# A change to a kernel

A Trainium2 kernel in Tile. Each change is traced through the code before it is run; then its result is given, and at the end why.

## The inputs

From the reference program:

~~~python
kernel_name = 'mk_adj_preln_d2_adj_64_eb52b3'
_drawn_inputs = setup_inputs
def setup_inputs(seed: int = 0):
    np.random.seed(seed)
    _w = jnp.asarray
    def _rec_inputs():
        import jax
        import jax.numpy as jnp
        _gk = jax.random.key(seed)
        x = -0.006082 + 1.001 * jax.random.normal(jax.random.fold_in(_gk, 1), (128, 128, 64), jnp.float32)
        _a = jax.random.bernoulli(jax.random.fold_in(_gk, 2), 0.0625, (128, 128, 128))
        _a = jnp.logical_or(_a, jnp.swapaxes(_a, -1, -2))
        _a = jnp.logical_or(_a, jnp.eye(128, dtype=bool))
        _af = _a.astype(jnp.float32)
        _af = _af * jax.random.uniform(jax.random.fold_in(_gk, 3), (128, 128, 128), jnp.float32, 0.05, 4.42607)
        adj = _af
        return x, adj
    x, adj = _rec_inputs()
    def _L0_gnn_setup():
        import jax, jax.numpy as jnp
        import numpy as np
        key = jax.random.key(seed)
        ks = jax.random.split(key, 6)
        B, N, F, H, O = (2, 512, 64, 192, 64)
        x = jax.random.normal(ks[0], (B, N, F), dtype=jnp.float32)
        adj = jax.random.normal(ks[1], (B, N, N), dtype=jnp.float32)
        W1 = jax.random.normal(ks[2], (2 * F, H), dtype=jnp.float32) * (1.0 / np.sqrt(2 * F))
        b1 = jax.random.normal(ks[3], (H,), dtype=jnp.float32) * 0.02
        W2 = jax.random.normal(ks[4], (H, O), dtype=jnp.float32) * (1.0 / np.sqrt(H))
        b2 = jax.random.normal(ks[5], (O,), dtype=jnp.float32) * 0.02
        return {'x': x, 'adj': adj, 'W1': W1, 'b1': b1, 'W2': W2, 'b2': b2}
    _L0_gnn_all = _L0_gnn_setup()
    _L0_gnn_in = {k: v for k, v in _L0_gnn_all.items() if k in ('W1', 'b1', 'W2', 'b2', )}
    del _L0_gnn_all
    def _L1_gnn_setup():
        import jax, jax.numpy as jnp
        import numpy as np
        B, N, F_IN, F_OUT = (32, 2048, 64, 64)
        key = jax.random.key(seed)
        k1, k2, k3 = jax.random.split(key, 3)
        vertices = jax.random.normal(k1, (B, N, F_IN), dtype=jnp.float32)
        g_mat = jax.random.uniform(k2, (B, N, N), dtype=jnp.float32)
        W = jax.random.normal(k3, (F_OUT, F_IN), dtype=jnp.float32) * (1.0 / np.sqrt(F_IN))
        return {'vertices': vertices, 'g_mat': g_mat, 'W': W}
    _L1_gnn_all = _L1_gnn_setup()
    _L1_gnn_in = {k: v for k, v in _L1_gnn_all.items() if k in ('W', )}
    del _L1_gnn_all
    return {
        "x": x,
        "adj": adj,
        "L0_gnn_W1": _L0_gnn_in["W1"],
        "L0_gnn_b1": _L0_gnn_in["b1"],
        "L0_gnn_W2": _L0_gnn_in["W2"],
        "L0_gnn_b2": _L0_gnn_in["b2"],
        "L1_gnn_W": _L1_gnn_in["W"],
    }
def setup_inputs(seed=0):
    import zlib
    import numpy as np
    out = dict(_drawn_inputs(seed))
    spreads = {}
    factors = {}
    for name, (base, spread) in spreads.items():
        noise = np.random.default_rng([zlib.crc32(name.encode()), seed]).standard_normal(out[name].shape)
        drawn = base * np.exp(spread * noise) if base else spread * noise
        out[name] = jnp.asarray(drawn.astype(out[name].dtype))
    for name, factor in factors.items():
        out[name] = (out[name] * factor).astype(out[name].dtype)
    return out
~~~

## The kernel

This version passes the check below. Parts that the changes do not touch are left out, as marked.

~~~python
from contextlib import ExitStack
import concourse.bass as bass
import concourse.tile as tile
from concourse import mybir
from concourse.masks import make_identity
# ... lines 6 to 11 stand in the diff
AX = mybir.AxisListType
PSUM = bass.MemoryType.PSUM
BIG = 128.0
def dense_path(tc, x, adj, W1, b1, W2, b2, W, out):
    nc = tc.nc
    B, N, F = x.shape
    H = W1.shape[1]
    O = W2.shape[1]
    P = 128
    HC = H // 2
    NJ = 4
    EPS = 1e-5
    with ExitStack() as ctx:
        const = ctx.enter_context(tc.tile_pool(name="dconst", bufs=1))
        work = ctx.enter_context(tc.tile_pool(name="dwork", bufs=2))
        ps = ctx.enter_context(tc.tile_pool(name="dps", bufs=2, space=PSUM))
        ident = const.tile([P, P], F32, tag="dident", name="dident")
        make_identity(nc, ident)
        eps = const.tile([P, 1], F32, tag="deps", name="deps")
        nc.gpsimd.memset(eps, EPS)
        wa = const.tile([F, H], F32, tag="dwa", name="dwa")
        wb = const.tile([F, H], F32, tag="dwb", name="dwb")
        w2 = const.tile([HC, 2, O], F32, tag="dw2", name="dw2")
        b1c = const.tile([HC, 2], F32, tag="db1", name="db1")
        b2s = const.tile([P, O], F32, tag="db2", name="db2")
        wl = const.tile([O, F], F32, tag="dwl", name="dwl")
        wlt = const.tile([F, O], F32, tag="dwlt", name="dwlt")
        nc.sync.dma_start(wa, W1[0:F, :])
        nc.sync.dma_start(wb, W1[F : 2 * F, :])
        nc.sync.dma_start(w2, W2.rearrange("(c h) o -> h c o", h=HC))
        nc.sync.dma_start(b1c, b1.rearrange("(c h) -> h c", h=HC))
        nc.sync.dma_start(b2s, b2.unsqueeze(0).to_broadcast([P, O]))
        nc.sync.dma_start(wl, W)
        pw = ps.tile([F, O], F32, tag="dsm", name="dpw")
        nc.tensor.transpose(pw, wl, ident[0:O, 0:O])
        nc.vector.tensor_copy(wlt, pw)
        def norm(src, tag):
            sm = work.tile([P, 1], F32, tag="dsmm", name=f"dsm{tag}")
            nc.vector.tensor_reduce(sm, src, AX.X, ALU.add)
# ... lines 51 to 65 left out
        with tc.For_i(0, B, 1) as b:
# ... lines 67 to 84 left out
            for c in range(2):
# ... lines 86 to 97 left out
                hm.append(work.tile([HC, N], F32, tag=f"dhm{c}", name=f"dhm{c}"))
            for jb in range(N // NJ):
# ... lines 100 to 109 left out
                js = slice(jb * NJ, (jb + 1) * NJ)
# ... lines 111 to 140 left out
def kernel_body(
# ... lines 142 to 145 left out
    W1: bass.AP,
    b1: bass.AP,
# ... lines 148 to 151 left out
):
    nc = tc.nc
    def mm(*args, **kw):
        return tc.keep_in_program_order(nc.tensor.matmul(*args, **kw))
    def tp(*args, **kw):
        return tc.keep_in_program_order(nc.tensor.transpose(*args, **kw))
    class Engine:
        held = True
        def __init__(self, engine):
            self.engine = engine
        def __getattr__(self, name):
            f = getattr(self.engine, name)
            def call(*args, **kw):
                ins = f(*args, **kw)
                return tc.keep_in_program_order(ins) if Engine.held else ins
            return call
    vec, act, pool, sp = (Engine(e) for e in (nc.vector, nc.scalar, nc.gpsimd, nc.sync))
    B, N, F = x.shape
    H = W1.shape[1]
    O = W2.shape[1]
    P = 128
    G = 4
    NG = B // G
    D = 6
    E = 128
    Q = 4
    QN = N // Q
    JH = 64
# ... lines 180 to 186 stand in the diff
    ovf = flag.tile([P, G], F32, tag="ovf", name="ovf")
    vec.memset(ovf, 0.0)
    ovi = flag.tile([1, 1], I32, tag="ovi", name="ovi")
    with ExitStack() as main:
        const = main.enter_context(tc.tile_pool(name="const", bufs=1))
        loads = main.enter_context(tc.tile_pool(name="loads", bufs=2))
        grp = main.enter_context(tc.tile_pool(name="grp", bufs=2))
        one = main.enter_context(tc.tile_pool(name="one", bufs=1))
        tmp = main.enter_context(tc.tile_pool(name="tmp", bufs=2))
        ps_g = main.enter_context(tc.tile_pool(name="ps_g", bufs=3, space=PSUM))
        ps_m = main.enter_context(tc.tile_pool(name="ps_m", bufs=2, space=PSUM))
        def gtile(name):
            return ps_g.tile([P, 2, 512], F32, tag="g", name=name)
        def mtile(name):
            return ps_m.tile([P, 512], F32, tag="m", name=name)
        eps = const.tile([P, 1], F32, tag="eps", name="eps")
        pool.memset(eps, EPS)
        first = const.tile([P, 1], F32, tag="first", name="first")
        act.activation(first, eps, AF.Sqrt)
        w2bd = const.tile([P, 2, O], F32, tag="w2bd", name="w2bd")
        vec.memset(w2bd, 0.0)
        wl1 = const.tile([P, P], F32, tag="wl1", name="wl1")
        vec.memset(wl1, 0.0)
        ident = const.tile([P, P], F32, tag="ident", name="ident")
        make_identity(nc, ident)
        id64 = const.tile([P, 4], F32, tag="id64", name="id64")
        vec.tensor_tensor(id64, ident[:, 0:4], ident[:, F : F + 4], ALU.add)
        ones = const.tile([P, P], F32, tag="ones", name="ones")
        pool.memset(ones, 1.0)
        oneb = const.tile([P, P], BF16, tag="oneb", name="oneb")
        vec.memset(oneb, 1.0)
        upper = const.tile([P, P], F32, tag="upper", name="upper")
        pool.affine_select(
            upper, ones, pattern=[[1, P]], base=0, channel_multiplier=-1,
            compare_op=ALU.is_gt, fill=0.0,
# ... lines 222 to 258 stand in the diff
        w2a = const.tile([C0, O], F32, tag="w2a", name="w2a")
        w2h = const.tile([C0, O], F32, tag="w2h", name="w2h")
        wl1t = const.tile([P, P], F32, tag="wl1t", name="wl1t")
        b2s = const.tile([P, O], F32, tag="b2s", name="b2s")
        b1c = const.tile([P, 1], F32, tag="b1c", name="b1c")
        bias = const.tile([P, H + O], F32, tag="bias", name="bias")
# ... lines 265 to 278 stand in the diff
                sp.dma_start(w2bd[s, p, :], W2[C0:H, :])
                sp.dma_start(wl1[s, s], W)
        b1x = tmp.tile([P, P], F32, tag="qj", name="b1x", bufs=1)
        wT = one.tile([P, P], F32, tag="wT", name="wT")
        def weights_a():
            vec.tensor_scalar(w2h, w2a, 0.5, None, ALU.mult)
            vec.tensor_copy(b1x, b1c.to_broadcast([P, P]))
        def weights_b():
# ... lines 287 to 297 stand in the diff
        def weights_c(pc):
            left = bias
            for i in range(3):
                pt = one.tile([P, H + O], BF16, tag=f"bp{i}", name=f"bp{i}")
                vec.tensor_copy(pt, left)
                if i == 0:
                    vec.tensor_scalar(biasp, pt, id64[:, i : i + 1], None, ALU.mult)
                    vec.tensor_copy(wp[:, 2 * H : 2 * H + O], pc[:, 0:O])
                else:
                    vec.scalar_tensor_tensor(
                        biasp, pt, id64[:, i : i + 1], biasp, ALU.mult, ALU.add
                    )
                if i < 2:
                    nxt = one.tile([P, H + O], F32, tag=f"br{i}", name=f"br{i}")
                    vec.tensor_tensor(nxt, left, pt, ALU.subtract)
                    left = nxt
        def weights_d():
            pl = mtile("pl")
# ... lines 316 to 321 stand in the diff
            return t.unsqueeze(axis).to_broadcast(shape)
        def norm_a(src, u):
            st = tmp.tile([P, G, 6], F32, tag="st", name=f"st{u}")
            mv = tmp.tile([P, G, 2], F32, tag="mv", name=f"mv{u}")
            for b in range(G):
                vec.bn_stats(st[:, b, :], src[:, b, :])
            for b in range(G):
                vec.bn_aggr(mv[:, b, :], st[:, b, :])
            return mv
        def norm_b(src, mv, to, u):
            sd = tmp.tile([P, G], F32, tag="sd", name=f"sd{u}")
            sq = act.activation(sd, mv[:, :, 1], AF.Sqrt, bias=eps)
            if u == "a1":
                tc.keep_in_program_order(sq)
            rs = tmp.tile([P, G], F32, tag="rs", name=f"rs{u}")
            vec.reciprocal(rs, sd)
            mr = tmp.tile([P, G], F32, tag="mr", name=f"mr{u}")
            vec.scalar_tensor_tensor(mr, mv[:, :, 0], -1.0, rs, ALU.mult, ALU.mult)
            for b in range(G):
                act.activation(
                    to(b), src[:, b, :], AF.Relu, bias=mr[:, b : b + 1], scale=rs[:, b : b + 1]
                )
        def load(g):
            d = groups[g] = {}
            d["x"] = loads.tile([P, G, F], F32, tag="x", name=f"x{g}", bufs=3)
            sp.dma_start(d["x"], x[g * G : (g + 1) * G].rearrange("b n f -> n b f"))
            d["adj"] = loads.tile([P, G, N], F32, tag="adj", name=f"adj{g}")
            sp.dma_start(d["adj"], adj[g * G : (g + 1) * G].rearrange("b j k -> j b k"))
        def pre_adj(g):
            d = groups[g]
            pt = mtile(f"pt{g}")
            for b in range(G):
                tp(pt[:, b * N : (b + 1) * N], d["adj"][:, b, :], ident)
            d["adjT"] = grp.tile([P, G, N], F32, tag="adjT", name=f"adjT{g}", bufs=3)
# ... lines 356 to 362 stand in the diff
        def pre_norm(g):
            d = groups[g]
            d["h"] = tmp.tile([P, 2, 2, F], F32, tag="h", name=f"h{g}", bufs=1)
            norm_b(d["x"], d["mv"], lambda b: d["h"][:, b % 2, b // 2, :], f"a{g}")
        def pre_rank(g):
            d = groups[g]
            pq = mtile(f"pq{g}")
            mm(
                pq, triq, d["maskT"].rearrange("k b j -> k (b j)"), start=True, stop=True
            )
            d["qs"] = grp.tile([P, G, N], BF16, tag="qs", name=f"qs{g}")
            qf = d["qs"].rearrange("k b j -> k (b j)")
            act.activation(qf, pq, AF.Copy)
            d["ov"] = grp.tile([P, G, N], BF16, tag="ov", name=f"ov{g}")
            vec.tensor_scalar(d["ov"], d["qs"], float(D) + BIG, None, ALU.is_ge)
# ... lines 378 to 417 stand in the diff
            for r in range(2):
                tp(
                    ph[:, r * N : (r + 1) * N],
                    d["h"][:, r].rearrange("n p f -> n (p f)"),
                    ident,
                )
            d["hT"] = tmp.tile([P, 2, N], F32, tag="hT", name=f"hT{g}", bufs=1)
            act.activation(
                d["hT"].rearrange("p r n -> p (r n)"), ph[:, 0 : 2 * N], AF.Copy
            )
        def pre_count(g):
            d = groups[g]
# ... lines 430 to 445 stand in the diff
                d["half"], pd[:, G : 2 * G], -0.5, 0.5, ALU.mult, ALU.add
            )
            d["nb"] = tmp.tile([P, G], BF16, tag="nb", name=f"nb{g}")
            vec.tensor_copy(d["nb"], pd[:, G : 2 * G])
# ... lines 450 to 456 stand in the diff
            for p in range(2):
                s = slice(p * F, (p + 1) * F)
                mm(
                    pp[:, p, 0 : 2 * H + O], d["hT"][s, r], wp[s, :],
                    start=True, stop=False, skip_group_check=True,
                )
            for p in range(2):
                s = slice(p * F, (p + 1) * F)
                mm(
                    pp[:, p, H : 2 * H + O], oneb[s, :], biasp[s, :],
# ... lines 467 to 521 stand in the diff
            mm(pv[:, 0:G], upb, d["nb"], start=True, stop=True)
            mm(pv[:, G : 2 * G], oneb, d["nb"], start=True, stop=True)
            vec.tensor_tensor(ovf, ovf, pv[:, G : 2 * G], ALU.max)
            mid = tmp.tile([P, G], F32, tag="mid", name=f"mid{g}")
            vec.tensor_tensor(mid, d["half"], pv[:, 0:G], ALU.subtract)
            d["et"] = tmp.tile([P, G, E], F32, tag="et", name=f"et{g}", bufs=1)
            for b in range(G):
                act.activation(d["et"][:, b, :], iov, AF.Abs, bias=mid[:, b : b + 1])
        def pre_place(g):
            d = groups[g]
            pj = mtile(f"pj{g}")
            for b in range(G):
                mm(
                    pj[:, b * N : (b + 1) * N], d["ov"][:, b, :], trib,
                    start=b == 0, stop=False, skip_group_check=True,
                )
            mm(
# ... lines 539 to 545 stand in the diff
            for b in range(G):
# ... lines 547 to 560 stand in the diff
        def pre_edge_d(g):
            d = groups[g]
            pg = mtile(f"pgq{g}")
            for b in range(G):
                mm(
# ... lines 566 to 572 stand in the diff
        def edge_x(g, r):
            d = groups[g]
            if r == 0:
                d["X"] = grp.tile([P, G, H], F32, tag="X", name=f"X{g}", bufs=1)
            px = mtile(f"px{g}_{r}")
# ... lines 578 to 591 stand in the diff
            for p in range(2):
                bs = slice(2 * p, 2 * p + 2)
                pool.tensor_tensor(
                    d["hs"][:, bs], d["hm0"][:, 0, bs], d["hm0"][:, 1, bs], ALU.add
                )
        def edge_sum(g):
            d = groups[g]
            ph = mtile(f"pe0{g}")
            for b in range(G):
# ... lines 601 to 610 stand in the diff
                d["u0"], ph.rearrange("h (b j) -> h b j", b=G), d["hs"], ALU.add
            )
        def edge_sum1(g):
            d = groups[g]
            ph = mtile(f"pe1{g}")
            for i, (l, m) in enumerate((("X", "RT"), ("z", None))):
                for b in (0, 2, 1, 3):
                    p, r = b // 2, b % 2
                    mm(
                        ph[p * C1 : (p + 1) * C1, r * N : (r + 1) * N], d[l][:, b, C0:H],
                        d[m][:, b, :] if m else mident, start=i + r == 0, stop=i == 1,
                        skip_group_check=True,
                    )
            d["u1"] = tmp.tile([P, 2, N], F32, tag="u1", name=f"u1{g}", bufs=1)
            vec.tensor_tensor(
                d["u1"], ph[:, 0 : 2 * N].rearrange("h (r j) -> h r j", r=2), d["hm1"], ALU.add
            )
        def post0(g):
            d = groups[g]
            py = mtile(f"py{g}")
            d["py"] = py
            for p in range(2):
                s = slice(p * O, (p + 1) * O)
                mm(
                    py[s, 0 : 2 * N], w2h,
                    d["u0"][:, 2 * p : 2 * p + 2].rearrange("h r j -> h (r j)"),
                    start=True, stop=False, skip_group_check=True,
                )
            w = w2bd.rearrange("h p o -> h (p o)")
            mm(
                py[:, 0 : 2 * N], w, d["u1"].rearrange("h r j -> h (r j)"),
                start=False, stop=True, skip_group_check=True,
            )
            d["ys"] = tmp.tile([P, 2, N], F32, tag="ys", name=f"ys{g}", bufs=1)
            act.activation(
                d["ys"].rearrange("p r j -> p (r j)"), py[:, 0 : 2 * N], AF.Copy
            )
        def post1(g):
            d = groups[g]
            pt = mtile(f"pty{g}")
            for r in range(2):
                tp(pt[:, r * N : (r + 1) * N], d["ys"][:, r], ident)
            d["x1"] = grp.tile([P, G, F], F32, tag="x1", name=f"x1{g}")
            vec.tensor_tensor(
# ... lines 655 to 657 left out
                ALU.add,
            )
            d["mv"] = norm_a(d["x1"], f"b{g}")
        def post2(g):
            d = groups[g]
            d["h2"] = tmp.tile([P, G, F], F32, tag="h2", name=f"h2{g}", bufs=1)
            norm_b(d["x1"], d["mv"], lambda b: d["h2"][:, b, :], f"b{g}")
        def post3(g):
            d = groups[g]
            pg = mtile(f"pga{g}")
            for b in (0, 2, 1, 3):
                p, r = b // 2, b % 2
                mm(
                    pg[p * F : (p + 1) * F, r * N : (r + 1) * N], d["h2"][:, b], d["adjT"][:, b],
                    start=True, stop=True,
                )
            d["agg"] = tmp.tile([P, 2, N], F32, tag="agg", name=f"agg{g}", bufs=1)
            act.activation(
                d["agg"].rearrange("p r n -> p (r n)"), pg[:, 0 : 2 * N], AF.Copy
            )
        def post4(g):
            d = groups.pop(g)
            po = mtile(f"po{g}")
            por = po[:, 0 : G * O].rearrange("j (p r o) -> j r p o", p=2, r=2)
            for r in range(2):
                mm(por[:, r], d["agg"][:, r], wl1t, start=True, stop=True)
            ot = tmp.tile([P, G, O], F32, tag="ot", name=f"ot{g}", bufs=1)
            vec.tensor_tensor(
                ot, po[:, 0 : G * O].rearrange("j (b o) -> j b o", b=G), d["x1"], ALU.add
# ... lines 687 to 805 stand in the diff
        weights_a()
        pre_adj(0)
        pre_norm(0)
        pc = weights_b()
# ... lines 810 to 852 stand in the diff
        for t in range(T):
            pieces(BEHIND, t, NG - 1)
        om = one.tile([P, 1], F32, tag="om", name="om")
        vec.tensor_reduce(om, ovf, AX.X, ALU.max)
        vec.tensor_scalar(ovi, om[0:1, :], float(E), None, ALU.is_gt)
    over = nc.values_load(ovi[0:1, 0:1], min_val=0, max_val=1)
    with tc.If(over > 0):
        dense_path(tc, x, adj, W1, b1, W2, b2, W, out)
_INS = ["x", "adj", "L0_gnn_W1", "L0_gnn_b1", "L0_gnn_W2", "L0_gnn_b2", "L1_gnn_W"]
_OUTS = [((128, 128, 64), "float32")]
def kernel(**inputs):
# ... lines 864 to 869 left out
    arrays, args = {}, []
    for name in _INS:
        a = _np.ascontiguousarray(inputs[name])
        arrays[f"in_{name}_dram"] = a
        args.append(nc.dram_tensor(f"in_{name}_dram", a.shape, _mybir.dt.from_np(a.dtype), kind="ExternalInput").ap())
    for i, (shape, dtype) in enumerate(_OUTS):
        dt = _mybir.dt.from_np(_np.dtype(dtype))
        args.append(nc.dram_tensor(f"out_{i}_dram", shape, dt, kind="ExternalOutput").ap())
    with _tile.TileContext(nc) as tc:
        kernel_body(tc, *args)
    r = _run(nc, [arrays], core_ids=[0])
    got = tuple(r.results[0][f"out_{i}_dram"] for i in range(len(_OUTS)))
    return got[0]
~~~

## The check

Each version is built for the chip and then run in the instruction-level simulator with its race detector on. The run must end, and the outputs must be finite and agree with the reference within bounds. A version can fail by a data race, a semaphore race, a deadlock, NaN or inf, wrong values, a read of memory that it has not written, or a refusal by the build. The simulator fills memory that was never written with NaN and refuses most reads of bytes that still belong to an earlier tile. Tile gives a tile its slot at its first write; tiles of one tag take their slots in the order in which the code first writes them, while other ready work may be reordered; a deadlock over slots is found when the kernel is built.

## Change 1, to the kernel above

~~~diff
--- before.py
+++ after.py
@@ -6,6 +6,7 @@
 from concourse._compat import with_exitstack
 F32 = mybir.dt.float32
 BF16 = mybir.dt.bfloat16
+F32R = mybir.dt.float32r
 I32 = mybir.dt.int32
 AF = mybir.ActivationFunctionType
 ALU = mybir.AluOpType
@@ -180,7 +181,8 @@
     ND = D * JH
     C0 = 128
     C1 = H - C0
-    K3 = 3 * QN
+    CA = 2 * H + C1
+    CW = CA + 2 * H
     EPS = 1e-5
     assert N == P and F == 64 and O == F and C1 == 64 and B == NG * G
     flag = ctx.enter_context(tc.tile_pool(name="flag", bufs=1))
@@ -222,37 +224,31 @@
         )
         trib = const.tile([P, P], BF16, tag="trib", name="trib")
         vec.scalar_tensor_tensor(trib, ident, BIG, upper, ALU.mult, ALU.add)
-        triq = const.tile([P, P], BF16, tag="triq", name="triq")
-        vec.memset(triq, 0.0)
+        triq = const.tile([P, P], F32R, tag="triq", name="triq")
+        vec.memset(triq.bitcast(F32), 0.0)
         for q in range(Q):
             s = slice(q * QN, (q + 1) * QN)
             vec.tensor_copy(triq[s, s], trib[s, s])
-        triq3 = tmp.tile([P, Q, 3, QN], BF16, tag="u0", name="triq3", bufs=1)
-        for part in range(3):
-            vec.tensor_copy(
-                triq3[:, :, part], triq.rearrange("p (q j) -> p q j", q=Q)
-            )
         iov = const.tile([P, E], F32, tag="iov", name="iov")
         pool.iota(
             iov, pattern=[[1, E]], base=0, channel_multiplier=0,
             allow_small_or_imprecise_dtypes=True,
         )
-        rks = const.tile([P, D, G * N], BF16, tag="rks", name="rks")
-        for i in range(D):
-            pool.memset(rks[:, i], float(i) + BIG)
         mident = const.tile([P, P], F32, tag="mident", name="mident")
-        identb = const.tile([P, P], BF16, tag="identb", name="identb")
+        identr = const.tile([P, P], F32R, tag="identr", name="identr")
+        oner = const.tile([P, 2], F32R, tag="oner", name="oner")
         id32 = const.tile([P, QN], F32, tag="id32", name="id32")
-        id3 = const.tile([P, QN], BF16, tag="id3", name="id3")
+        id32r = const.tile([P, QN], F32R, tag="id32r", name="id32r")
         upb = const.tile([P, P], BF16, tag="upb", name="upb")
         ioe = const.tile([P, E], F32, tag="ioe", name="ioe")
         def constants():
             vec.tensor_scalar(mident, ident, -1.0, None, ALU.mult)
-            vec.tensor_copy(identb, ident)
+            vec.tensor_copy(identr, ident)
             vec.tensor_reduce(
                 id32, ident.rearrange("p (q j) -> p j q", q=Q), AX.X, ALU.add
             )
-            vec.tensor_copy(id3, id32)
+            vec.tensor_copy(id32r, id32)
+            vec.tensor_copy(oner, ones[:, 0:2])
             vec.tensor_copy(upb, upper)
             vec.tensor_scalar(ioe, iov, BIG, None, ALU.add)
         w1 = const.tile([P, 2, H], F32, tag="w1", name="w1")
@@ -265,14 +261,26 @@
         wp = const.tile([P, 2 * H + O], F32, tag="wp", name="wp")
         wab = wp[:, H : 2 * H]
         biasp = const.tile([P, H + O], BF16, tag="biasp", name="biasp")
+        K0 = (slice(0, C0), slice(C1, H))
+        K1 = (slice(C0, H), slice(0, C1))
+        def halves(p):
+            return ((K0[p], slice(0, C0)), (K1[p], slice(C0, H)))
         def weight_loads():
             act.dma_start(w2a, W2[0:C0, :])
             act.dma_start(b1c, b1[0:C0].unsqueeze(1))
-            act.dma_start(bias[:, 0:H], b1.unsqueeze(0).to_broadcast([P, H]))
+            for p in range(2):
+                for to, us in halves(p):
+                    act.dma_start(
+                        bias[p * F : (p + 1) * F, to],
+                        b1[us].unsqueeze(0).to_broadcast([F, us.stop - us.start]),
+                    )
             act.dma_start(b2s, b2.unsqueeze(0).to_broadcast([P, O]))
             for p in range(2):
                 s = slice(p * F, (p + 1) * F)
-                sp.dma_start(w1[s], W1.rearrange("(t f) h -> f t h", t=2))
+                for to, us in halves(p):
+                    sp.dma_start(
+                        w1[s, :, to], W1[:, us].rearrange("(t f) h -> f t h", t=2)
+                    )
         def weight_loads2():
             for p in range(2):
                 s = slice(p * F, (p + 1) * F)
@@ -287,11 +295,14 @@
             pb = mtile("pb")
             mm(pb[:, 0:O], b1x, w2h, start=True, stop=True)
             vec.tensor_tensor(wab, w1[:, 0], w1[:, 1], ALU.add)
-            pw = mtile("pw")
-            tp(pw[:, 0:P], wab[:, 0:C0], ident)
+            pw = [mtile(f"pw{p}") for p in range(2)]
+            for p in range(2):
+                s = slice(p * F, (p + 1) * F)
+                tp(pw[p][:, 0:F], wab[s, K0[p]], ident[s, s])
             vec.tensor_tensor(bias[:, H : H + O], pb[:, 0:O], b2s, ALU.add)
             vec.tensor_scalar(wp[:, 0:H], w1[:, 1], -1.0, None, ALU.mult)
-            vec.tensor_copy(wT, pw[:, 0:P])
+            for p in range(2):
+                vec.tensor_copy(wT[:, p * F : (p + 1) * F], pw[p][:, 0:F])
             pc = mtile("pc")
             mm(pc[:, 0:O], wT, w2h, start=True, stop=True)
             return pc
@@ -316,6 +327,20 @@
             tp(pl[:, 0:P], wl1, ident)
             vec.tensor_copy(wl1t, pl[:, 0:P])
         groups: dict[int, dict] = {}
+        cas = []
+        for i in range(2):
+            t = const.tile([P, 2, 2, CW], F32R, tag=f"ca{i}", name=f"ca{i}")
+            pool.memset(t[:, :, :, H : H + C1].bitcast(F32), 0.0)
+            cas.append(t)
+        def ca_of(g, part, t, b, us=None):
+            p, r = b // 2, b % 2
+            a = CA + p * H if t else p * (H + C1)
+            us = us[p] if us else slice(0, H)
+            return cas[g % 2][:, part, r, a + us.start : a + us.stop]
+        def window(g, part, r, a):
+            return cas[g % 2][:, part, r, a : a + P]
+        LOWER, UPPER = C0, H
+        ROWS = [slice(q * QN, (q + 1) * QN) for q in range(Q)]
         def bc(t, n, axis):
             shape = list(t.shape)
             shape.insert(axis, n)
@@ -356,7 +381,7 @@
             act.activation(
                 d["adjT"].rearrange("k b j -> k (b j)"), pt, AF.Copy
             )
-            d["maskT"] = grp.tile([P, G, N], BF16, tag="maskT", name=f"maskT{g}")
+            d["maskT"] = grp.tile([P, G, N], F32R, tag="maskT", name=f"maskT{g}")
             vec.tensor_scalar(d["maskT"], d["adjT"], 0.0, None, ALU.is_gt)
             if "mv" not in d:
                 d["mv"] = norm_a(d["x"], f"a{g}")
@@ -378,40 +403,12 @@
         def pre_slots(g, first, last):
             d = groups[g]
             if first == 0:
-                d["S"] = one.tile([P, D, G * N], BF16, tag="S", name=f"S{g}")
-            n = last - first
-            vec.tensor_tensor(
-                d["S"][:, first:last], bc(d["qs"].rearrange("k b j -> k (b j)"), n, 1),
-                rks[:, first:last], ALU.is_equal,
-            )
-            if last < D:
-                return
-            d["S3"] = grp.tile([K3, Q, D, G * N], BF16, tag="S3", name=f"S3{g}")
-            for q in range(Q):
-                for part in range(3):
-                    sp.dma_start(
-                        d["S3"][part * QN : (part + 1) * QN, q],
-                        d["S"][q * QN : (q + 1) * QN],
-                    )
-        def first_ranks(g, qp):
-            d = groups[g]
-            pk = gtile(f"pk{g}_{qp}")
-            if qp == 0:
-                d["q3"] = tmp.tile([K3, Q, G * N], BF16, tag="T", name=f"q3{g}", bufs=3)
-            for i in range(2):
-                q = 2 * qp + i
-                mm(
-                    pk[0:K3, i], triq3[:, q].rearrange("k t j -> k (t j)"),
-                    d["maskT"].rearrange("k b j -> k (b j)"), start=True, stop=True,
-                )
-            act.activation(d["q3"][:, 2 * qp : 2 * qp + 2], pk[0:K3], AF.Copy)
-        def first_slots(g, q):
-            d = groups[g]
-            if "S3" not in d:
-                d["S3"] = grp.tile([K3, Q, D, G * N], BF16, tag="S3", name=f"S3{g}")
-            vec.tensor_tensor(
-                d["S3"][:, q], bc(d["q3"][:, q], D, 1), rks[0:K3], ALU.is_equal
-            )
+                d["S"] = grp.tile([P, D, G * N], F32R, tag="S", name=f"S{g}")
+            for i in range(first, last):
+                vec.tensor_scalar(
+                    d["S"][:, i], d["qs"].rearrange("k b j -> k (b j)"), float(i) + BIG, None,
+                    ALU.is_equal,
+                )
         def pre_hT(g):
             d = groups[g]
             ph = mtile(f"ph{g}")
@@ -430,16 +427,20 @@
             pd = mtile(f"pd{g}")
             for b in range(G):
                 mm(
-                    pd[:, b : b + 1], d["maskT"][:, b, :], oneb[:, 0:1], start=True, stop=True
-                )
+                    pd[:, 2 * (G + b) : 2 * (G + b) + 2], d["maskT"][:, b, :], oner,
+                    start=True, stop=True,
+                )
+            for b in range(G):
                 mm(
                     pd[:, G + b : G + b + 1], d["ov"][:, b, :], oneb[:, 0:1], start=True, stop=True
                 )
-            d["dn"] = grp.tile([P, 2, G], F32, tag="dn", name=f"dn{g}")
-            vec.tensor_copy(d["dn"].rearrange("j t b -> j (t b)"), pd[:, 0 : 2 * G])
+            d["dn"] = grp.tile([P, G], F32, tag="dn", name=f"dn{g}")
+            vec.tensor_copy(
+                d["dn"], pd[:, 2 * G : 4 * G].rearrange("j (b t) -> j b t", t=2)[:, :, 0]
+            )
             d["ns"] = grp.tile([P, G], F32, tag="ns", name=f"ns{g}")
             vec.scalar_tensor_tensor(
-                d["ns"], pd[:, G : 2 * G], float(Q * D), d["dn"][:, 0], ALU.add, ALU.subtract
+                d["ns"], pd[:, G : 2 * G], float(Q * D), d["dn"], ALU.add, ALU.subtract
             )
             d["half"] = tmp.tile([P, G], F32, tag="half", name=f"half{g}")
             vec.tensor_scalar(
@@ -450,7 +451,6 @@
         def pre_proj(g, r):
             d = groups[g]
             if r == 0:
-                d["ca"] = grp.tile([P, 3, 2, G, H], BF16, tag="ca", name=f"ca{g}")
                 d["z"] = grp.tile([P, G, H], F32, tag="z", name=f"z{g}")
                 d["e"] = grp.tile([P, G, O], F32, tag="e", name=f"e{g}", bufs=3)
             pp = gtile(f"pp{g}_{r}")
@@ -467,55 +467,41 @@
                     start=False, stop=True, skip_group_check=True,
                 )
             x = pp[:, :, 0 : 2 * H].rearrange("n p (t u) -> n p t u", t=2)
-            parts = [
-                d["ca"][:, i].rearrange("n t (p r) u -> n r p t u", p=2)[:, r] for i in range(3)
-            ]
-            act.activation(parts[0], x, AF.Copy)
-            rest = tmp.tile([P, 2, 2, H], F32, tag="rest", name=f"rest{g}_{r}")
+            def part(i, t):
+                c = cas[g % 2][:, i, r]
+                c = c[:, CA:CW] if t else c[:, 0 : 2 * (H + C1)]
+                return c.rearrange("n (p u) -> n p u", p=2)[:, :, 0:H]
+            for t in range(2):
+                act.activation(part(0, t), x[:, :, t], AF.Copy)
             def zs():
                 for p in range(2):
                     b = 2 * p + r
-                    for us, f in ((slice(0, C0), AF.Abs), (slice(C0, H), AF.Relu)):
+                    for (of, us), f in zip(halves(p), (AF.Abs, AF.Relu)):
                         act.activation(
-                            d["z"][:, b, us], x[:, p, 1, us], f, scale=d["ns"][:, b : b + 1]
+                            d["z"][:, b, us], x[:, p, 1, of], f, scale=d["ns"][:, b : b + 1]
                         )
             def es():
                 for p in range(2):
                     b = 2 * p + r
                     act.activation(
                         d["e"][:, b], pp[:, p, 2 * H : 2 * H + O], AF.Copy,
-                        scale=d["dn"][:, 0, b : b + 1],
-                    )
-            def second():
-                act.activation(parts[1], rest, AF.Copy)
-            def third(engine):
-                for t in range(2):
-                    engine.tensor_tensor(
-                        parts[2][:, :, t], rest[:, :, t], parts[1][:, :, t], ALU.subtract
-                    )
-            def add_x():
-                pool.tensor_tensor(d["e"], d["e"], d["x"], ALU.add)
-            if g == 0:
-                vec.tensor_tensor(rest, x, parts[0], ALU.subtract)
-                return zs, es, second, third, add_x
+                        scale=d["dn"][:, b : b + 1],
+                    )
             zs()
             es()
-            vec.tensor_tensor(rest, x, parts[0], ALU.subtract)
-            second()
-            third(pool)
+            for t in range(2):
+                vec.tensor_tensor(part(1, t), x[:, :, t], part(0, t), ALU.subtract)
             if r == 1:
-                add_x()
+                pool.tensor_tensor(d["e"], d["e"], d["x"], ALU.add)
         def pre_stack(g):
             d = groups[g]
-            d["k3"] = grp.tile([K3, Q, 2, G, H], BF16, tag="k3", name=f"k3{g}")
-            order = [(part, q) for part in range(3) for q in range(Q)]
-            if g == 0:
-                order = [(part, q) for qp in range(2) for part in range(3) for q in (2 * qp, 2 * qp + 1)]
-            for part, q in order:
-                sp.dma_start(
-                    d["k3"][part * QN : (part + 1) * QN, q],
-                    d["ca"][q * QN : (q + 1) * QN, part],
-                )
+            d["ar"] = grp.tile([P, Q, 2, 2, 2 * H], F32R, tag="ar", name=f"ar{g}")
+            for w in range(Q):
+                for q in range(Q):
+                    sp.dma_start(
+                        d["ar"][ROWS[q], w].bitcast(F32),
+                        cas[g % 2][ROWS[w], :, :, CA:CW].bitcast(F32),
+                    )
         def pre_edge_a(g):
             d = groups[g]
             pv = mtile(f"pv{g}")
@@ -539,7 +525,7 @@
                 pj.rearrange("j (b k) -> j b k", b=G), upb, bc(d["nb"], N, 2),
                 start=False, stop=True, skip_group_check=True,
             )
-            d["qj"] = tmp.tile([P, G, N], BF16, tag="qj", name=f"qj{g}", bufs=1)
+            d["qj"] = tmp.tile([P, G, N], F32R, tag="qj", name=f"qj{g}", bufs=1)
             act.activation(d["qj"].rearrange("j b k -> j (b k)"), pj, AF.Copy)
         def pre_edge_b(g):
             d = groups[g]
@@ -547,14 +533,14 @@
                 act.activation(
                     d["et"][:, b, :], d["et"][:, b, :], AF.Relu, bias=d["half"][:, b : b + 1]
                 )
-            d["R"] = grp.tile([P, G, E], BF16, tag="R", name=f"R{g}")
+            d["R"] = grp.tile([P, G, E], F32R, tag="R", name=f"R{g}")
             act.activation(d["R"], d["et"], AF.Relu, bias=ones[:, 0:1], scale=-1.0)
         def pre_edge_c(g):
             d = groups[g]
             pr = mtile(f"prt{g}")
             for b in range(G):
                 mm(
-                    pr[:, b * N : (b + 1) * N], d["R"][:, b, :], identb, start=True, stop=True
+                    pr[:, b * N : (b + 1) * N], d["R"][:, b, :], identr, start=True, stop=True
                 )
             d["RT"] = grp.tile([P, G, N], F32, tag="RT", name=f"RT{g}")
             act.activation(d["RT"].rearrange("e b j -> e (b j)"), pr, AF.Copy)
@@ -566,7 +552,7 @@
                     pg[:, b * E : (b + 1) * E], d["qj"][:, b, :], d["R"][:, b, :],
                     start=True, stop=True,
                 )
-            d["S2"] = grp.tile([P, G, E], BF16, tag="S2", name=f"S2{g}")
+            d["S2"] = grp.tile([P, G, E], F32R, tag="S2", name=f"S2{g}")
             vec.tensor_tensor(
                 d["S2"], pg.rearrange("k (b e) -> k b e", b=G), bc(ioe, G, 1), ALU.is_equal
             )
@@ -578,14 +564,15 @@
             for p in range(2):
                 b = 2 * p + r
                 for t, one_hot in enumerate(("S2", "R")):
-                    for i in range(3):
+                    for i in range(2):
                         mm(
-                            px[:, p * H : (p + 1) * H], d[one_hot][:, b, :], d["ca"][:, i, t, b],
-                            start=t + i == 0, stop=t + i == 3,
+                            px[:, p * H : (p + 1) * H], d[one_hot][:, b, :], ca_of(g, i, t, b),
+                            start=t + i == 0, stop=t + i == 2,
                         )
-            pxv = px[:, 0 : 2 * H].rearrange("e (p u) -> e p u", p=2)
-            act.activation(d["X"][:, r::2, 0:C0], pxv[:, :, 0:C0], AF.Abs)
-            act.activation(d["X"][:, r::2, C0:H], pxv[:, :, C0:H], AF.Relu)
+            wide = px.rearrange("e (p u) -> e p u", p=2)[:, :, 0:C0]
+            act.activation(d["X"][:, r::2, 0:C0], wide, AF.Abs)
+            slim = px[:, C0 : C0 + 2 * C1].rearrange("e (p u) -> e p u", p=2)
+            act.activation(d["X"][:, r::2, C0:H], slim, AF.Relu)
         def slot_sum(g):
             d = groups[g]
             d["hs"] = tmp.tile([P, G, N], F32, tag="hs", name=f"hs{g}", bufs=1)
@@ -601,10 +588,10 @@
                 o = ph[:, b * N : (b + 1) * N]
                 mm(o, d["X"][:, b, 0:C0], d["RT"][:, b, :], start=True, stop=False)
                 mm(o, d["z"][:, b, 0:C0], mident, start=False, stop=False)
-                for i in range(3):
+                for i in range(2):
                     mm(
-                        o, d["ca"][:, i, 0, b, 0:C0], d["maskT"][:, b, :],
-                        start=False, stop=i == 2,
+                        o, ca_of(g, i, 0, b, K0), d["maskT"][:, b, :],
+                        start=False, stop=i == 1,
                     )
             d["u0"] = tmp.tile([P, G, N], F32, tag="u0", name=f"u0{g}", bufs=1)
             vec.tensor_tensor(
@@ -687,119 +674,102 @@
             )
             sp.dma_start(out[g * G : (g + 1) * G].rearrange("b n o -> n b o"), ot)
         class Job:
-            def __init__(self, g, kind, b, jh, qp):
-                self.g, self.kind, self.b, self.jh, self.qp = g, kind, b, jh, qp
-                self.gt = gtile(f"g{g}_{kind}_{b}_{jh}_{qp}")
-                if kind == 0:
-                    self.parts = [(b, slice(0, C0), slice(0, P))]
+            def __init__(self, g, kind, b, jh):
+                self.g, self.kind, self.b, self.jh = g, kind, b, jh
+                self.gt = [gtile(f"g{g}_{kind}_{b}_{jh}_{i}") for i in range(2)]
+            def bank(self, q):
+                return self.gt[q // 2][:, q % 2, 0:ND].rearrange("h (d j) -> h d j", d=D)
+            def nodes(self, q, n, part):
+                g, b = self.g, self.b
+                if self.kind == 0:
+                    c = ca_of(g, part, 0, b, K0)
                 else:
-                    self.parts = [
-                        (2 * p + b, slice(C0, H), slice(p * C1, (p + 1) * C1)) for p in range(2)
-                    ]
-            def cols(self, rows, i):
-                return self.gt[rows, i, 0:ND].rearrange("h (d j) -> h d j", d=D)
+                    c = window(g, part, b, (LOWER, UPPER)[n])
+                j0 = (b + 2 * n) * N + self.jh * JH
+                mm(
+                    self.bank(q), c[ROWS[q]], groups[g]["S"][ROWS[q], :, j0 : j0 + JH],
+                    start=n + part == 0, stop=False, skip_group_check=True,
+                )
+            def centres(self, q, v, part):
+                g, b = self.g, self.b
+                p, r = b // 2, b % 2
+                a = (C0, p * (H + C1))[self.kind == 0]
+                mm(
+                    self.bank(q)[:, :, v * QN : (v + 1) * QN],
+                    groups[g]["ar"][ROWS[q], 2 * self.jh + v, part, r, a : a + P],
+                    bc(id32r[ROWS[q]], D, 1),
+                    start=False, stop=v + part == 2, skip_group_check=True,
+                )
             def fill(self):
-                d = groups[self.g]
-                j0 = self.jh * JH
-                for i in range(2):
-                    q = 2 * self.qp + i
-                    for b, us, rows in self.parts:
-                        mm(
-                            self.cols(rows, i), d["k3"][:, q, 0, b, us],
-                            d["S3"][:, q, :, b * N + j0 : b * N + j0 + JH],
-                            start=True, stop=False, skip_group_check=True,
-                        )
-                for w in range(2):
-                    for i in range(2):
-                        for b, us, rows in self.parts:
-                            mm(
-                                self.cols(rows, i)[:, :, w * QN : (w + 1) * QN],
-                                d["k3"][:, 2 * self.jh + w, 1, b, us], bc(id3[0:K3, :], D, 1),
-                                start=False, stop=w == 1, skip_group_check=True,
-                            )
+                rounds = [(self.nodes, n) for n in range(1 + self.kind)]
+                rounds += [(self.centres, v) for v in range(2)]
+                for f, n in rounds:
+                    for part in range(2):
+                        for q in range(Q):
+                            f(q, n, part)
             def drain(self):
-                g, b, jh, qp = self.g, self.b, self.jh, self.qp
+                g, b = self.g, self.b
                 d = groups[g]
-                js = slice(jh * JH, (jh + 1) * JH)
+                js = slice(self.jh * JH, (self.jh + 1) * JH)
                 if self.kind == 0:
                     if "hm0" not in d:
                         d["hm0"] = grp.tile([P, 2, G, N], F32, tag="hm0", name=f"hm0{g}")
-                    vec.tensor_reduce(
-                        d["hm0"][:, qp, b, js],
-                        self.gt[:, :, 0:ND].rearrange("h i (d j) -> h j i d", d=D),
-                        AX.XY, ALU.add, apply_absolute_value=True,
-                    )
+                    for n in range(2):
+                        vec.tensor_reduce(
+                            d["hm0"][:, n, b, js],
+                            self.gt[n][:, :, 0:ND].rearrange("h i (d j) -> h j i d", d=D),
+                            AX.XY, ALU.add, apply_absolute_value=True,
+                        )
                     return
-                key = f"T{b}_{jh}"
-                if key not in d:
-                    d[key] = tmp.tile([P, 2, 2 * D, JH], F32, tag="T", name=f"{key}_{g}", bufs=3)
-                    d[key + "n"] = 0
-                act.activation(
-                    d[key][:, qp].rearrange("h (i d) j -> h i d j", i=2),
-                    self.gt[:, :, 0:ND].rearrange("h i (d j) -> h i d j", d=D),
-                    AF.Relu,
-                )
-                d[key + "n"] += 1
-                t = d[key]
-                for n in (D, D // 2):
-                    pool.tensor_tensor(t[:, qp, 0:n], t[:, qp, 0:n], t[:, qp, n : 2 * n], ALU.add)
-                if d[key + "n"] == 2:
-                    if "hm1" not in d:
-                        d["hm1"] = grp.tile([P, 2, N], F32, tag="hm1", name=f"hm1{g}")
-                    n = D // 2
-                    pool.tensor_tensor(t[:, 0, 0:n], t[:, 0, 0:n], t[:, 1, 0:n], ALU.add)
-                    pool.tensor_tensor(t[:, 0, 0], t[:, 0, 0], t[:, 0, 1], ALU.add)
-                    pool.tensor_tensor(d["hm1"][:, b, js], t[:, 0, 0], t[:, 0, 2], ALU.add)
+                t = tmp.tile([P, 4 * D, JH], F32, tag="T", name=f"T{g}_{b}_{self.jh}", bufs=3)
+                for n in range(2):
+                    act.activation(
+                        t[:, 2 * n * D : 2 * (n + 1) * D].rearrange("h (i d) j -> h i d j", i=2),
+                        self.gt[n][:, :, 0:ND].rearrange("h i (d j) -> h i d j", d=D),
+                        AF.Relu,
+                    )
+                if "hm1" not in d:
+                    d["hm1"] = grp.tile([P, 2, N], F32, tag="hm1", name=f"hm1{g}")
+                n = D // 2
+                for m in (2 * D, D, n):
+                    pool.tensor_tensor(t[:, 0:m], t[:, 0:m], t[:, m : 2 * m], ALU.add)
+                pool.tensor_tensor(t[:, 0], t[:, 0], t[:, 1], ALU.add)
+                pool.tensor_tensor(d["hm1"][:, b, js], t[:, 0], t[:, 2], ALU.add)
         AHEAD = {
             0: (pre_adj,),
-            2: (pre_norm, pre_hT,),
-            3: (pre_rank, lambda g: pre_slots(g, 0, 2),),
-            4: (lambda g: pre_slots(g, 2, 4),),
-            5: (pre_count,),
-            6: (lambda g: pre_slots(g, 4, D),),
-            7: (lambda g: pre_proj(g, 0),),
-            9: (pre_edge_a,),
-            12: (lambda g: pre_proj(g, 1), pre_stack,),
-            19: (pre_edge_b,),
-            20: (pre_place,),
-            21: (pre_edge_c,),
-            23: (pre_edge_d,),
+            1: (pre_norm, pre_hT, pre_rank),
+            2: (lambda g: pre_slots(g, 0, 3), pre_count),
+            3: (lambda g: pre_slots(g, 3, D), lambda g: pre_proj(g, 0),),
+            4: (pre_edge_a,),
+            6: (lambda g: pre_proj(g, 1), pre_stack),
+            9: (pre_edge_b, pre_place),
+            10: (pre_edge_c,),
+            11: (pre_edge_d,),
         }
         OWN = {
-            14: (lambda g: edge_x(g, 0),),
-            15: (lambda g: edge_x(g, 1),),
+            7: (lambda g: edge_x(g, 0),),
+            8: (lambda g: edge_x(g, 1),),
         }
         BEHIND = {
             0: (slot_sum,),
             1: (edge_sum,),
-            4: (edge_sum1,),
-            8: (post0,),
-            10: (post1,),
-            15: (post2,),
-            16: (post3,),
-            19: (post4,),
+            2: (edge_sum1,),
+            4: (post0,),
+            5: (post1,),
+            7: (post2,),
+            8: (post3,),
+            10: (post4,),
         }
         ORDER = []
         for r in range(2):
-            for jh in range(2):
-                ORDER += [(0, b, jh, qp) for b in (r, 2 + r) for qp in range(2)]
-                ORDER += [(1, r, jh, qp) for qp in range(2)]
+            for s in range(2):
+                ORDER += [(0, 2 * s + r, 0), (0, 2 * s + r, 1), (1, r, s)]
         T = len(ORDER)
         def pieces(table, t, g):
             if 0 <= g < NG:
                 for f in table.get(t, ()):
                     if (f, g) not in early:
                         f(g)
-        ORDER0 = []
-        for jh in range(2):
-            for qp in range(2):
-                ORDER0 += [(0, b, jh, qp) for b in range(G)] + [(1, r, jh, qp) for r in range(2)]
-        c0s = [a for a in ORDER if a[0] == 0]
-        c1s = [a for a in ORDER if a[0] == 1]
-        ORDERL = []
-        for i in range(4):
-            ORDERL += c0s[3 * i : 3 * i + 3] + c1s[2 * i : 2 * i + 2]
-        ORDERL += c0s[12:]
         load(0)
         weight_loads()
         groups[0]["mv"] = norm_a(groups[0]["x"], "a0")
@@ -810,43 +780,31 @@
         load(1)
         weight_loads2()
         pre_hT(0)
-        first_ranks(0, 0)
         weights_c(pc)
         constants()
         pre_rank(0)
         pre_count(0)
-        steps = [pre_proj(0, 0), pre_proj(0, 1)]
-        for (zs, es, second, third, add_x), engine in zip(steps, (pool, vec)):
-            if engine is vec:
-                first_slots(0, 0)
-            second()
-            third(engine)
+        pre_proj(0, 0)
+        pre_slots(0, 0, D)
+        pre_proj(0, 1)
         pre_stack(0)
-        first_ranks(0, 1)
-        first_slots(0, 1)
-        for zs, es, second, third, add_x in steps:
-            zs()
-            es()
-        add_x()
-        first_slots(0, 2)
         pre_adj(1)
         pre_norm(1)
-        first_slots(0, 3)
         Engine.held = False
         early = {(f, 1) for f in (pre_adj, pre_norm)}
         FIRST = {
-            2: pre_edge_a, 4: pre_place, 6: lambda g: weights_d(), 7: pre_edge_b, 9: pre_edge_d, 10: pre_edge_c
+            1: (pre_edge_a,), 2: (pre_place,), 3: (lambda g: weights_d(), pre_edge_b),
+            4: (pre_edge_c,), 5: (pre_edge_d,),
         }
         for g in range(NG):
             if 0 < g < NG - 1:
                 load(g + 1)
-            order = ORDER0 if g == 0 else ORDERL if g == NG - 1 else ORDER
-            for t, args in enumerate(order):
+            for t, args in enumerate(ORDER):
                 job = Job(g, *args)
                 job.fill()
                 job.drain()
-                if g == 0 and t in FIRST:
-                    FIRST[t](0)
+                if g == 0:
+                    pieces(FIRST, t, g)
                 pieces(OWN, t, g)
                 pieces(BEHIND, t, g - 1)
                 pieces(AHEAD, t, g + 1)
~~~

### Trace

1. Hunks in order.
- `F32R` is added. `K3` is replaced by `CA = 448` and `CW = 832`.
- `triq`, `identr`, `oner` and `id32r` become float32r; `triq3` and `rks` go.
- `halves(p)` rotates the columns of `w1` and `bias` on partitions 64:128.
- `pw` becomes two tiles of tag "m".
- `cas` is two const tiles [128,2,2,832] with a zero gap at 192:256.
- `maskT`, `S`, `qj`, `R` and `S2` become float32r; `S` moves to `grp`; `S3`, `q3` and `k3` go.
- `pre_count` gets new columns in `pd`.
- `pre_proj` splits into two float32r parts.
- `pre_stack` fills `ar` with 16 DMAs.
- `edge_x` and `edge_sum` use two parts; the `stop` condition and the `wide`/`slim` views change.
- `Job` takes two "g" tiles, one bank per row tile.
- The schedule tables shrink to 12 steps.

2. SBUF per partition.
- const: `cas` 26,624; `wp` 1,792; `w1` 1,536; `bias` 1,024; about fifteen small tiles, 8 KiB. About 39 KB.
- loads: 3,072 + 4,096 = 7,168.
- grp: `S` 2×12,288; `ar` 2×24,576; `adjT` 6,144; `maskT`, `R`, `RT`, `S2` 4,096 each; `qs`, `ov` 2,048 each; `z` 6,144; `e` 3,072; `X` 3,072; `hm0` 8,192; `hm1` 2,048; `x1` 2,048. Total 124,928.
- tmp: `T` 3×6,144; `qj`, `et`, `hs`, `u0` 2,048 each; seven tiles of 1,024; about 34.5 KB.
- one: about 4 KB.
The sum is about 210,000 bytes against about 212,992 usable (the Trainium skill, "SBUF — State Buffer", gives about 208 KiB), so it is added up exactly.
- const: `eps` 32, `first` 32, `w2bd` 512, `wl1` 512, `ident` 512, `id64` 32, `ones` 512, `oneb` 256, `upper` 512, `trib` 256, `triq` 512, `iov` 512, `mident` 512, `identr` 512, `oner` 32, `id32` 128, `id32r` 128, `upb` 256, `ioe` 512, `w1` 1,536, `w2a` 256, `w2h` 256, `wl1t` 512, `b2s` 256, `b1c` 32, `bias` 1,024, `wp` 1,792, `biasp` 512, `cas` 26,624 = 39,072. The earlier estimate holds.
- grp: 124,928 + `dn`, `ns` 128 = 125,056.
- tmp: 18,432 + 8,192; `h`, `hT`, `u1`, `ys`, `h2`, `agg`, `ot` 7,168; small ones (`st` 192, seven at 64) 640 = 34,432.
- one: `wT` 512, `bp` 1,536, `br` 2,048, `om` 32 = 4,128.
- flag: 64.
Total 39,072 + 7,168 + 125,056 + 34,432 + 4,128 + 64 = 209,920, which is 3,072 bytes under the figure.

3. PSUM. "g" takes 3×2 banks and "m" 2 banks, 8 in all, as before. A job holds two "g" slots and the next job's first tile takes the third. Its second tile needs the release of the previous `gt[0]`, which depends only on that job's drain, written earlier. `weights_b` holds `pb`, `pw0`, `pw1` against 2 slots: `pw1` needs `pb` released, and `pb`'s only reader is `bias[:, H:H+O] = pb + b2s` on the vector engine. Ahead of that reader stands only the `wab` add, which needs `w1` alone, so no cycle forms.

4. Row tiles. `bank(q)` gives q=0..3 four distinct banks, each written only from `ROWS[q]`. `pw[p]` has one tile per row half. ND = 384 ≤ 512. `start=n + part == 0` clears each bank once, across all 128 partitions.

5. Column layout. For p=1, K0 = 64:192 and K1 = 0:64, so `w1[64:128, :, 0:64]` holds W1 columns 128:192 and `[.., 64:192]` holds 0:128. In `cas`, C(p0) occupies 0:192, zeros 192:256, C(p1) 256:448, A(p0) 448:640, A(p1) 640:832.
- Kind 1, n=0: window 128:256 = C1(p0) then zeros. n=1: window 192:320 = zeros then C1(p1). `j0 = (r+2n)*128` picks graph r and then r+2.
- `centres` kind 1: `a = C0`, `ar` columns 128:256 = A C1(p0), A C1(p1). This matches.
- Kind 0, p=1: `a = 256`, columns 256:384 = 192+64 to 192+192, the K0 part. Correct.
- `ar[ROWS[q], w]` covers all q and w before the first read; node w·32+j with w = 2jh+v matches the column jh·64+v·32+j.

6. `pd`. Degrees go to columns 8:16, overflow counts to 4:8. Each matmul has start and stop, so nothing accumulates across them. `dn` reads 8, 10, 12, 14, all written. Columns 0:4 are no longer read.

7. `edge_x` views. `px[:, p*192:(p+1)*192]` is written over 0:384. `wide` reads 0:128 and 256:384; `slim` reads 128:256. Both lie within written columns and in the right order for the rotation.

8. `stop` flags. In `edge_x`, (t,i) runs (0,0), (0,1), (1,0), (1,1); `t+i == 2` holds only on the last. The old `== 3` with i up to 2 likewise held only at (1,2). In `centres`, `v+part == 2` is the last write per bank. The p=1 `start` clears the bits after the p=0 group is complete, so no sum is lost.

9. Slot order for group 0. `pre_edge_a` at t=1, `pre_place` at 2, `pre_edge_b` at 3, c at 4, d at 5, `edge_x` at 7. For group 1, `pre_edge_a` runs at t=4 and writes `et` (bufs=1); group 0's `et` was last read at t=3. `qj` of group 0 is written at t=2, read at t=5; group 1's comes at t=9. `b1x` shares the tag and is read in `weights_b`. `early` is defined before `pieces(FIRST…)` runs.

10. Is `cas[g % 2]` overwritten too soon? `edge_sum(g-1)` reads it at t=1 of group g, and `pre_proj(g+1, 0)` rewrites the same tile at t=3. The read comes first in the code and Tile orders the write after it. `edge_sum1` does not read `cas`. `maskT` (2 slots): group g+1's is written at t=0 by `pre_adj`, while group g-1's is read by `edge_sum` at t=1, with group g's also live. The old tables had the same steps, but that alone is not a close: the write is held until the release, `edge_sum(g-1)` needs `slot_sum`, `X` and an "m" slot, and `Engine.held = False` frees the vector engine. The matmuls stay in program order: `pre_adj`'s transposes precede `edge_sum` and `pt` is released by the `adjT` copy, while `pre_rank` follows `edge_sum` because BEHIND precedes AHEAD at t=1. No cycle.

11. Operand types. Each matmul pairs float32r with float32r, or float32 with float32: `ca_of` with `maskT`, `R` with `identr`, `X` with `RT`. The DMAs bitcast both sides to F32, since the Trainium skill, "DMA: Bandwidth & Descriptors", states that a float32r destination casts and that needs GpSimd. Whether `ar`, filled through an F32 view, is accepted as a float32r operand, and whether float32r allows 32-row tiles at partition 96, the Trainium skill does not say. `part(1) = x − part(0)` carries the rounding remainder.

12. Weighing. No certain fault was found. The riskiest new access is the float32r matmul on `ar[ROWS[q], …]` in `centres`; its bytes are closed by the 16 DMAs in `pre_stack` and its bank by `bank(q)`. The remaining risk is a build refusal, over the 3 KiB space margin or a float32r rule. The forecast is that the version passes.

Verdict before the run: it passes the check (chance of passing: 62 in 100).

### Result

The version passed the check. It also gave the right result on a Trainium2 chip.

## Why change 1 passed

A near version failed with a data race:

~~~text
PsumBankConflict: PSUM bank conflict (core 0): PE WRITE(pw_185) and the earlier PE WRITE(pw_185) both use PSUM bank 6, partitions 0-31, and nothing orders them: the earlier instruction is PE instruction #6 and engine PE is only synchronized with PE instructions through #4. PSUM collision: two Tensor Engine matmuls from different row tiles (stationary operands at SBUF partitions 0 and 64, tiling mode 64x128) write the same PSUM bank quadrant (partitions 0-127 and 0-127) without ordering. The PE array runs different row tiles of one tiling mode concurrently; on trn2 this is NRT error 1004 (PSUM_COLLISION) at 4 or more fp32 columns per matmul and silently wrong sums at 1-2 columns.
[cut]
~~~

From that version to this one (the hunks that bear on the fault; 4 others are left out):

~~~diff
--- before.py
+++ after.py
@@ -296,11 +296,12 @@
             mm(pb[:, 0:O], b1x, w2h, start=True, stop=True)
             vec.tensor_tensor(wab, w1[:, 0], w1[:, 1], ALU.add)
-            pw = mtile("pw")
+            pw = [mtile(f"pw{p}") for p in range(2)]
             for p in range(2):
                 s = slice(p * F, (p + 1) * F)
-                tp(pw[:, s], wab[s, K0[p]], ident[s, s])
+                tp(pw[p][:, 0:F], wab[s, K0[p]], ident[s, s])
             vec.tensor_tensor(bias[:, H : H + O], pb[:, 0:O], b2s, ALU.add)
             vec.tensor_scalar(wp[:, 0:H], w1[:, 1], -1.0, None, ALU.mult)
-            vec.tensor_copy(wT, pw[:, 0:P])
+            for p in range(2):
+                vec.tensor_copy(wT[:, p * F : (p + 1) * F], pw[p][:, 0:F])
             pc = mtile("pc")
             mm(pc[:, 0:O], wT, w2h, start=True, stop=True)
@@ -663,80 +674,66 @@
             )
             sp.dma_start(out[g * G : (g + 1) * G].rearrange("b n o -> n b o"), ot)
-        ROWS = [slice(q * QN, (q + 1) * QN) for q in range(Q)]
-        THERE, BACK = tuple(range(Q)), tuple(reversed(range(Q)))
         class Job:
-            def __init__(self, g, kind, b, s):
-                self.g, self.kind, self.b, self.s = g, kind, b, s
-                self.gt = [gtile(f"g{g}_{kind}_{b}_{s}_{i}") for i in range(2)]
-            def bank(self, jh, i):
-                n = (jh + self.s) % 2
-                return self.gt[n][:, i, 0:ND].rearrange("h (d j) -> h d j", d=D)
+            def __init__(self, g, kind, b, jh):
+                self.g, self.kind, self.b, self.jh = g, kind, b, jh
+                self.gt = [gtile(f"g{g}_{kind}_{b}_{jh}_{i}") for i in range(2)]
+            def bank(self, q):
+                return self.gt[q // 2][:, q % 2, 0:ND].rearrange("h (d j) -> h d j", d=D)
             def nodes(self, q, n, part):
-                g, b, jh = self.g, self.b, (self.s + q) % 2
+                g, b = self.g, self.b
                 if self.kind == 0:
                     c = ca_of(g, part, 0, b, K0)
                 else:
                     c = window(g, part, b, (LOWER, UPPER)[n])
-                j0 = (b + 2 * n) * N + jh * JH
-                mm(
-                    self.bank(jh, q // 2), c[ROWS[q]], groups[g]["S"][ROWS[q], :, j0 : j0 + JH],
+                j0 = (b + 2 * n) * N + self.jh * JH
+                mm(
+                    self.bank(q), c[ROWS[q]], groups[g]["S"][ROWS[q], :, j0 : j0 + JH],
                     start=n + part == 0, stop=False, skip_group_check=True,
                 )
-            def centres(self, w, n, part):
-                g, b, v = self.g, self.b, w % 2
-                if self.kind == 0:
-                    a = ca_of(g, part, 1, b, K0)
-                else:
-                    a = window(g, part, b, BOTH)
-                mm(
-                    self.bank(w // 2, (v + n) % 2)[:, :, v * QN : (v + 1) * QN],
-                    a[ROWS[w]], bc(id32r[ROWS[w]], D, 1),
-                    start=False, stop=n + part == 2, skip_group_check=True,
+            def centres(self, q, v, part):
+                g, b = self.g, self.b
+                p, r = b // 2, b % 2
+                a = (C0, p * (H + C1))[self.kind == 0]
+                mm(
+                    self.bank(q)[:, :, v * QN : (v + 1) * QN],
+                    groups[g]["ar"][ROWS[q], 2 * self.jh + v, part, r, a : a + P],
+                    bc(id32r[ROWS[q]], D, 1),
+                    start=False, stop=v + part == 2, skip_group_check=True,
                 )
             def fill(self):
                 rounds = [(self.nodes, n) for n in range(1 + self.kind)]
-                rounds += [(self.centres, n) for n in range(2)]
-                order = THERE
+                rounds += [(self.centres, v) for v in range(2)]
                 for f, n in rounds:
                     for part in range(2):
-                        for q in order:
+                        for q in range(Q):
                             f(q, n, part)
-                        order = BACK if order is THERE else THERE
             def drain(self):
                 g, b = self.g, self.b
                 d = groups[g]
-                halves_of_j = [(n + self.s) % 2 for n in range(2)]
+                js = slice(self.jh * JH, (self.jh + 1) * JH)
                 if self.kind == 0:
                     if "hm0" not in d:
                         d["hm0"] = grp.tile([P, 2, G, N], F32, tag="hm0", name=f"hm0{g}")
-                    for n, jh in enumerate(halves_of_j):
+                    for n in range(2):
                         vec.tensor_reduce(
-                            d["hm0"][:, n, b, jh * JH : (jh + 1) * JH],
+                            d["hm0"][:, n, b, js],
                             self.gt[n][:, :, 0:ND].rearrange("h i (d j) -> h j i d", d=D),
                             AX.XY, ALU.add, apply_absolute_value=True,
                         )
                     return
-                t = tmp.tile([P, 2, 2 * D, JH], F32, tag="T", name=f"T{g}_{b}_{self.s}", bufs=4)
-                for n, jh in enumerate(halves_of_j):
+                t = tmp.tile([P, 4 * D, JH], F32, tag="T", name=f"T{g}_{b}_{self.jh}", bufs=3)
+                for n in range(2):
                     act.activation(
-                        t[:, jh].rearrange("h (i d) j -> h i d j", i=2),
+                        t[:, 2 * n * D : 2 * (n + 1) * D].rearrange("h (i d) j -> h i d j", i=2),
                         self.gt[n][:, :, 0:ND].rearrange("h i (d j) -> h i d j", d=D),
                         AF.Relu,
                     )
-                n = D // 2
-                for m in (D, n):
-                    pool.tensor_tensor(t[:, :, 0:m], t[:, :, 0:m], t[:, :, m : 2 * m], ALU.add)
-                o = d.pop(f"T{b}", None)
-                if o is None:
-                    d[f"T{b}"] = t
-                    return
                 if "hm1" not in d:
                     d["hm1"] = grp.tile([P, 2, N], F32, tag="hm1", name=f"hm1{g}")
-                pool.tensor_tensor(t[:, :, 0:n], t[:, :, 0:n], o[:, :, 0:n], ALU.add)
-                pool.tensor_tensor(t[:, :, 0], t[:, :, 0], t[:, :, 1], ALU.add)
-                pool.tensor_tensor(
-                    d["hm1"][:, b].rearrange("h (n j) -> h n j", n=2), t[:, :, 0], t[:, :, 2],
-                    ALU.add,
-                )
+                n = D // 2
+                for m in (2 * D, D, n):
+                    pool.tensor_tensor(t[:, 0:m], t[:, 0:m], t[:, m : 2 * m], ALU.add)
+                pool.tensor_tensor(t[:, 0], t[:, 0], t[:, 1], ALU.add)
+                pool.tensor_tensor(d["hm1"][:, b, js], t[:, 0], t[:, 2], ALU.add)
         AHEAD = {
             0: (pre_adj,),
~~~

The weakest place is PSUM written from different row tiles. The Trainium skill, "PSUM — Partial Sum Buffer", states that matmuls of different row tiles must not access one bank at the same time and that software has to keep them apart; the message says the same.

The change rotates the `w1` columns on partitions 64:128, so `weights_b` needs two transposes of `wab[s, K0[p]]`, one from partitions 0:64 and one from 64:128. The kernel before the change had one transpose over all 128 partitions, so one tile was enough.

The near version wrote both into one tile with `tp(pw[:, s], wab[s, K0[p]], ident[s, s])`. The message names two PE writes of `pw_185` in bank 6, with stationary operands at SBUF partitions 0 and 64. The columns, 0:64 and 64:128, are disjoint, and program order on the tensor engine did not count as ordering.

The line that keeps it right is `pw = [mtile(f"pw{p}") for p in range(2)]`: each transpose gets its own one-bank tile, and both are live until the copies into `wT`. `bank(q)`, which returns `self.gt[q // 2][:, q % 2, 0:ND]`, does the same for the four 32-row tiles of a job: both `nodes` and `centres` write it from `ROWS[q]` only. No run with only the `pw` lines changed is shown.

The trace in hindsight. Step 4 decided it: `pw[p]` has one tile per row half and `bank(q)` is fed only from `ROWS[q]`; step 3 closed the slot wait of `pw1` on `pb`.

The exact sums of step 2 stand, including 34,432 for `tmp` and the total of 209,920. Its rough count of "about fifteen small tiles" is wrong: the exact list has 25 besides `cas`, `wp`, `w1` and `bias`. Step 11 is false in saying that each matmul pairs float32r with float32r or float32 with float32: bf16 pairs remain, such as `d["ov"]` with `trib` and `upb` with `d["nb"]`. Step 3 leaves out that `pp` in `pre_proj` also takes a "g" slot, so the third slot is not always free for the next job's first tile. None of these changes the verdict.

Step 11 left float32r open; step 2's limit was approximate. The build and the chip run settle both: `ar` filled through F32 views, 32-row float32r tiles at partition 96, and the space total are accepted.

To carry over. When a change splits one tensor-engine instruction into several of one tiling mode whose operands start at different SBUF partitions, check that each row tile writes its own PSUM bank or quadrant, or that a wait or an explicit drain orders their writes. Disjoint columns of one bank and program order do not keep them apart.
